# A change to a kernel

A Trainium2 kernel in raw Bass for eight cores. Each change is traced through the code before it is run; then its result is given, and at the end why.

## The inputs

From the reference program:

~~~python
kernel_name = 'mk_seq_preln_d1_jaxref_1024_f6c294'
def setup_inputs(seed: int = 0):
    np.random.seed(seed)
    _w = jnp.asarray
    def _L0_attn_setup():
        import jax, jax.numpy as jnp
        import numpy as np
        B, S, D, G = (2, 2048, 1024, 8)
        key = jax.random.key(seed)
        ks = jax.random.split(key, 7)
        w = 0.02
        return {'hidden_states': jax.random.normal(ks[0], (B, S, D), jnp.float32), 'Wq': jax.random.normal(ks[1], (D, D), jnp.float32) * w, 'bq': jax.random.normal(ks[2], (D,), jnp.float32) * w, 'Wk': jax.random.normal(ks[3], (D, D), jnp.float32) * w, 'bk': jax.random.normal(ks[4], (D,), jnp.float32) * w, 'Wv': jax.random.normal(ks[5], (D, D), jnp.float32) * w, 'bv': jax.random.normal(ks[6], (D,), jnp.float32) * w}
    _L0_attn_in = _L0_attn_setup()
    def _L0_ffn_setup():
        import jax, jax.numpy as jnp
        import numpy as np
        DIM = 1024
        def _reference_tuple_inner(x, W_r, W_k, W_v, mu_r, mu_k):
            B, T, C = x.shape
            x_prev = jnp.concatenate([jnp.zeros((B, 1, C), x.dtype), x[:, :-1, :]], axis=1)
            xr = mu_r * x + (1.0 - mu_r) * x_prev
            xk = mu_k * x + (1.0 - mu_k) * x_prev
            r = jax.nn.sigmoid(jnp.einsum('btc,dc->btd', xr, W_r))
            k = jnp.einsum('btc,dc->btd', xk, W_k)
            k_act = jnp.square(jax.nn.relu(k))
            out = r * jnp.einsum('btc,dc->btd', k_act, W_v)
            new_state = x[:, -1, :]
            return (out, new_state)
        key = jax.random.key(seed)
        ks = jax.random.split(key, 6)
        B, T, C = (8, 2048, DIM)
        x = jax.random.normal(ks[0], (B, T, C), dtype=jnp.float32)
        s = 1.0 / np.sqrt(C)
        W_r = jax.random.uniform(ks[1], (C, C), jnp.float32, -s, s)
        W_k = jax.random.uniform(ks[2], (C, C), jnp.float32, -s, s)
        W_v = jax.random.uniform(ks[3], (C, C), jnp.float32, -s, s)
        mu_r = jax.random.uniform(ks[4], (C,), jnp.float32)
        mu_k = jax.random.uniform(ks[5], (C,), jnp.float32)
        return {'x': x, 'W_r': W_r, 'W_k': W_k, 'W_v': W_v, 'mu_r': mu_r, 'mu_k': mu_k}
    _L0_ffn_in = _L0_ffn_setup()
    _d = {
        "L0_attn_hidden_states": _L0_attn_in["hidden_states"],
        "L0_attn_Wq": _L0_attn_in["Wq"],
        "L0_attn_bq": _L0_attn_in["bq"],
        "L0_attn_Wk": _L0_attn_in["Wk"],
        "L0_attn_bk": _L0_attn_in["bk"],
        "L0_attn_Wv": _L0_attn_in["Wv"],
        "L0_attn_bv": _L0_attn_in["bv"],
        "L0_ffn_W_r": _L0_ffn_in["W_r"],
        "L0_ffn_W_k": _L0_ffn_in["W_k"],
        "L0_ffn_W_v": _L0_ffn_in["W_v"],
        "L0_ffn_mu_r": _L0_ffn_in["mu_r"],
        "L0_ffn_mu_k": _L0_ffn_in["mu_k"],
    }
    _x0 = _d["L0_attn_hidden_states"]
    _d["L0_attn_hidden_states"] = jax.random.normal(jax.random.fold_in(jax.random.key(seed), 1), (4, 4096, 1024), dtype=_x0.dtype)
    del _x0
    return _d
~~~

## The kernel

This version passes the check below. Parts that the changes do not touch are left out, as marked.

~~~python
import numpy as np
import ml_dtypes
import concourse.bass as bass
import concourse.mybir as mybir
from concourse.bass_utils import run_bass_kernel_spmd
F32 = mybir.dt.float32
BF16 = mybir.dt.bfloat16
I32 = mybir.dt.int32
AF = mybir.ActivationFunctionType
OP = mybir.AluOpType
AX = mybir.AxisListType
D = 1024
T = 4096
NH = 8
EPS = 1e-5
W = 228
NSL = 9
NQ = W * NSL
GW = NH * W
NBLK = 4
KPB = 8
SEGS = NBLK * NSL
NIT = SEGS * KPB
NB = NIT // 4
F0 = (NBLK - 1) * NSL
NCH = 5
CW = 2 * W
XW = CW + 1
LAG = 10
RING = 6
SCORE_LIMIT = 60.0 * 32.0
BASE = 16512
CONST_BYTES = 4096
KV0 = BASE + CONST_BYTES
WK0 = KV0 + 65536
WV0 = WK0 + 16384
XNT0 = WV0 + 16384
# ... lines 38 to 47 left out
EG0 = CXO0 + 7296
MT0 = EG0 + 43776
assert MT0 + 912 <= 229376
def unit_plan():
    after = {}
    early = [("V", c, p) for c in (0, 1) for p in range(4)]
    early += [("Q", c, p) for c in (2, 3) for p in range(4)]
    early += [("K", c, p) for c in (2, 3) for p in range(4)]
    early += [("V", c, p) for c in (2, 3) for p in range(4)]
    for n, u in enumerate(early):
        after[2 * n + 1] = u
    for blk in (1, 2):
        c0 = 2 * blk + 2
        late = [(kind, c, p) for kind in "KV" for c in (c0, c0 + 1) for p in range(4)]
# ... lines 62 to 70 stand in the diff
    x_h = nc.dram_tensor("x", [T, D], F32, kind="ExternalInput")
    wq_h = nc.dram_tensor("wq", [256, 4096], F32, kind="ExternalInput")
    wk_h = nc.dram_tensor("wk", [256, 4096], F32, kind="ExternalInput")
    wv_h = nc.dram_tensor("wv", [256, 4096], F32, kind="ExternalInput")
    wf_h = [nc.dram_tensor(n, [D, D], F32, kind="ExternalInput") for n in ("wkT", "wrT", "wvT")]
    cvec_h = nc.dram_tensor("cvec", [128, 40], F32, kind="ExternalInput")
    bv_h = nc.dram_tensor("bvrow", [1, D], F32, kind="ExternalInput")
    ident_h = nc.dram_tensor("ident", [128, 128], BF16, kind="ExternalInput")
# ... lines 79 to 85 stand in the diff
        return nc.alloc_sbuf_tensor_at(name, [128, cols], dt, offset=off)
    c0 = [BASE]
    def const(name, cols, dt):
        size = cols * (2 if dt == BF16 else 4)
        t = at(name, cols, dt, c0[0])
        c0[0] += (size + 31) // 32 * 32
        assert c0[0] <= KV0
# ... lines 93 to 97 left out
    cvec = const("cvecsb", 40, F32)
# ... lines 99 to 114 left out
    kT = [at("kT%d" % i, NH * 1024, BF16, KV0 + 32768 * i) for i in range(2)]
    vN = [at("vN%d" % i, KPB * D, BF16, KV0 + 32768 * i + 16384) for i in range(2)]
    wk = at("wk", 8 * D, BF16, WK0)
    wv = at("wv", 8 * D, BF16, WV0)
    wq = at("wq", 8 * D, BF16, KV0 + 49152)
# ... lines 120 to 126 stand in the diff
    den = [at("den%d" % i, 4 * W, F32, DEN0 + 3648 * i) for i in range(2)]
    d1 = at("d1", 16 * W, BF16, D10)
    cxo = at("cxo", GW, F32, CXO0)
    eg = [at("eg%d" % i, 2 * GW, BF16, EG0 + 7296 * i) for i in range(RING)]
    mtree = at("mtree", W, F32, MT0)
    xs = [at("xs%d" % i, D, F32, A0 + 4096 * i) for i in range(8)]
    gram = [at("gram%d" % i, D, BF16, A0 + 16384 + 2048 * i) for i in range(2)]
# ... lines 134 to 144 stand in the diff
    diff = at("diff", 8 * CW, BF16, KV0 + 16 * CW)
    xk = at("xk", 8 * CW, BF16, KV0 + 32 * CW)
    xnm = at("xnm", 8 * XW, BF16, KV0 + 48 * CW)
    assert 64 * CW <= A0 - XNT0 and 48 * CW + 16 * XW <= 32768
    wvT = at("wvTs", 8 * D, BF16, KV0 + 32768)
    xr = at("xr", 8 * CW, BF16, QSL0)
    rsg = at("rsg", 8 * CW, BF16, DEN0)
    kact = at("kact", 8 * CW, BF16, D10)
    go = [at("go%d" % i, 2 * CW, F32, EG0 + 8 * CW * i) for i in range(4)]
    ps = nc.alloc_psum_tensor("ps", [128, 4096], F32)
    def bank(i, n=512):
        return ps[:, i * 512:i * 512 + n]
    def bank16(i):
        return ps[:, i * 512:(i + 1) * 512].bitcast(BF16)
    def ap(t, off, dims):
        return bass.AP(t, off, [[t.shape[1], 128]] + dims)
    def psap(off, dims):
        return bass.AP(ps, off, [[4096, 128]] + dims)
    def sem(name):
        return nc.alloc_semaphore("k_" + name)
    d_cst, d_bv, d_mini = sem("d_cst"), sem("d_bv"), sem("d_mini")
    d_xs = [sem("d_xs%d" % i) for i in range(8)]
# ... lines 167 to 177 stand in the diff
    d_of = sem("d_of")
    s_one, s_bn, s_mv, s_ve, s_rs = sem("ones"), sem("bn"), sem("mv"), sem("veps"), sem("rstd")
    s_xn, s_wd, s_wa = sem("xn"), sem("wcastd"), sem("wcasta")
    s_lv, s_ra = sem("lnvar"), sem("rstda")
    s_bz, s_fr, s_pw, s_flag = sem("bvz"), sem("fr"), sem("pow"), sem("flag")
    s_fill, s_dr, s_half = sem("filled"), sem("drained"), sem("halffilled")
    s_qh, s_qc = sem("queryhalf"), sem("querycopy")
    s_cx, s_gd = sem("ctx"), sem("guard")
    s_d1, s_d2, s_dn, s_ln, s_rc = sem("d1"), sem("d2"), sem("den"), sem("ln"), sem("recip")
    s_pr, s_ea, s_ed = sem("prob"), sem("evact"), sem("evdve")
    s_xq, s_tr, s_st, s_sc, s_m2, s_va = (sem("xsquare"), sem("tree"), sem("sums"), sem("sumcopy"), sem("meansq"),
                                          sem("variance"))
    s_l2, s_r2, s_xc, s_c0, s_mu, s_h0 = (sem("lnvar2"), sem("rstd2"), sem("centred"), sem("column0"), sem("normed"),
                                          sem("halo"))
    s_df, s_mk, s_mr = sem("diff"), sem("mixk"), sem("mixr")
    s_ku, s_ru, s_vu = sem("kunit"), sem("runit"), sem("vunit")
    s_rl, s_sq, s_sg, s_tm, s_fin = sem("relu"), sem("square"), sem("sigm"), sem("gated"), sem("fin")
    start = [("T", t) for t in range(4)] + [("K", 0, 0), ("K", 0, 1)] + [("T", t) for t in range(4, 9)]
# ... lines 196 to 198 left out
    after = unit_plan()
    stream = list(start)
    for n in range(NIT):
        stream += [("S", n, 0), ("S", n, 1)] + ([after[n]] if n in after else [])
        if n == N_SUMS:
            stream.append(("ST",))
    use = {key: u for u, key in enumerate(stream)}
    pair_no = {key: k for k, key in enumerate(key for key in stream if key[0] in "KQV" and len(key) == 3)}
    last_of_chunk = {}
    for key in stream:
        if key[0] in "KQV" and len(key) == 3:
            last_of_chunk[key[1]] = use[key]
    norm_at, stats_at, root_at = {}, {}, {}
    for c, pair in PREP.items():
        for half, p in enumerate(pair):
            if p is None:
                continue
            stats_at[p], root_at[p + 1], norm_at[p + 2] = [4 * c + 2 * half], [4 * c + 2 * half], [4 * c + 2 * half]
    slices = [[0]] + [[2 * c - 1, 2 * c] for c in range(1, NCH)]
    width = [W * len(sl) for sl in slices]
    loaded = [16 * sum(len(sl) for sl in slices[:c + 1]) for c in range(NCH)]
    units = [("A", 1, 0), ("A", 1, 1)] + [("K", 0, d) for d in range(8)]
    units += [("R", 0, d) for d in range(8)] + [("V", 0, d) for d in range(8)]
    for c in range(1, NCH):
        units += [("K", c, d) for d in range(8)] + [("R", c, d) for d in range(2)]
        units += [("A", c + 1, h) for h in range(2)] if c + 1 < NCH else []
        units += [("R", c, d) for d in range(2, 8)] + [("V", c, d) for d in range(8)]
    unit_bank = {key: (u % 4 if u < 10 else (u - 8) % 8) for u, key in enumerate(units)}
# ... lines 227 to 230 left out
    def bank_free(e, key):
        prior = bank_prior[key]
        if prior is None:
            if unit_bank[key] < 4:
                e.wait_ge(s_dr, len(stream))
            else:
                e.wait_ge(s_ea, SEGS)
                e.wait_ge(s_ed, SEGS)
# ... lines 239 to 242 left out
        elif prior[0] == "V":
            e.wait_ge(s_tm, 8 * prior[1] + prior[2] + 1)
# ... lines 245 to 248 left out
    def pe_program(e):
        def begin(key):
            u = use[key]
            if u >= 2:
                e.wait_ge(s_dr, u - 1)
            return 2 * (u % 2)
        def turn(t):
# ... lines 256 to 263 left out
            r.then_inc(s_fill, 1)
# ... lines 265 to 268 left out
        def inputs_ready(c):
            if c < 2:
                e.wait_ge(s_dr, use["T", 4 * c + 3] + 1)
# ... lines 272 to 292 left out
        def pair(kind, c, p):
# ... lines 294 to 296 left out
            unit(kind, c, 2 * p + 1, b + 1).then_inc(s_fill, 1)
        def mini_queries():
            b = begin(("QM",))
            e.wait_ge(s_dr, use["T", 8] + 1)
# ... lines 301 to 306 left out
            r.then_inc(s_fill, 1)
        def grams(a):
# ... lines 309 to 311 left out
            for i in range(8):
                o = b * 512 + i * 128
                for cj in range(8):
                    part = w[:, cj * D + i * 128:cj * D + i * 128 + 128]
                    r = e.matmul(ps[:, o:o + 128], part, part, start=(i % 4 == 0 and cj == 0),
                                 stop=(i % 4 == 3 and cj == 7), skip_group_check=True)
            r.then_inc(s_fill, 1)
        def gram_squares(a):
            b = begin(("GG", a))
            e.wait_ge(s_dr, use["G", a] + 1)
            for i in range(8):
                o = b * 512 + i * 128
                part = gram[a][:, i * 128:i * 128 + 128]
                r = e.matmul(ps[:, o:o + 128], part, part, start=(i % 4 == 0), stop=(i % 4 == 3),
                             skip_group_check=True)
            r.then_inc(s_fill, 1)
        def sum_squares():
            b = begin(("O",))
            e.wait_ge(s_fr, 4)
            e.matmul(bank(b, 32), ones[:], fr[:], start=True, stop=True).then_inc(s_fill, 1)
# ... lines 332 to 344 left out
        def scores(n, hf):
# ... lines 346 to 348 left out
            if hf == 0 and kk == 0:
                if s < 2:
                    e.wait_ge(s_qc, 8)
                else:
                    e.wait_ge(d_ql[s % 2], 16 * (s // 2))
                if s % NSL == 0:
                    e.wait_ge(s_dr, use["K", 2 * blk + 1, 3] + 1)
# ... lines 356 to 359 left out
            r.then_inc(s_fill, 1)
        def ctx(m, hf):
            s, kk = m // KPB, m % KPB
            blk = s // NSL
            src = eg[(m // 2) % RING]
            e.wait_ge(s_pr, m // 2 + 1)
            if s % NSL == 0 and hf == 0:
                e.wait_ge(s_dr, use["V", 2 * blk + kk // 4, kk % 4] + 1)
# ... lines 368 to 377 left out
            r.then_inc(s_cx, 1)
        def first_sums():
# ... lines 380 to 383 left out
            r.then_inc(s_fill, 1)
        for n in range(NIT):
# ... lines 386 to 403 left out
            if n in after:
                pair(*after[n])
            if n == N_SUMS:
                first_sums()
        def sums(c, h):
            bank_free(e, ("A", c, h))
            e.wait_ge(s_tr, 6 * c + (6 if h == 0 else 3))
            e.matmul(fbank(("A", c, h), width[c]), ones[:], srhs[:, h * CW:h * CW + width[c]],
                     start=True, stop=True).then_inc(s_st, 1)
        def product(key, w, xin):
            for cj in range(8):
                r = e.matmul(fbank(key, width[key[1]]), w[:, cj * D + key[2] * 128:cj * D + key[2] * 128 + 128],
                             xin[:, cj * CW:cj * CW + width[key[1]]], start=(cj == 0), stop=(cj == 7))
# ... lines 417 to 429 stand in the diff
        def v_u(c, d):
            if c == 0 and d == 0:
                e.wait_ge(d_fl[2], 16)
            e.wait_ge(s_sq, 8 * c + 8)
            bank_free(e, ("V", c, d))
            product(("V", c, d), wvT, kact).then_inc(s_vu, 1)
        for m in range(NIT - LAG, NIT):
            ctx(m, 0)
            ctx(m, 1)
            if m == NIT - 7:
# ... lines 440 to 443 left out
            if m == NIT - 5:
# ... lines 445 to 450 left out
        for c in range(1, NCH):
            for d in range(8):
                k_u(c, d)
            for d in range(8):
                r_u(c, d)
                if d == 1 and c + 1 < NCH:
# ... lines 457 to 460 left out
    def act_program(e):
        def cast(k):
            w = (wk, wq, wv)[k // 2]
            e.wait_ge(d_w[k], 16)
            e.activation(ap(w, 4 * D + (k % 2) * 512, [[D, 4], [1, 512]]),
                         ap(stage[k], 4 * 512, [[512, 4], [1, 512]]), AF.Copy).then_inc(s_wa, 1)
        def drain_of(key):
            u = use[key]
            e.wait_ge(s_fill, u + 1)
            return 2 * (u % 2)
# ... lines 471 to 478 stand in the diff
                h, o = (c // 2) % 2, ((c % 2) * 4 + i // 2) * D + (i % 2) * 512
# ... lines 480 to 489 stand in the diff
            r = unit_evict(kind, c, 2 * p, b)
            if kind == "Q":
                r.then_inc(s_qh, 1)
            drain_of((kind, c, p))
            unit_evict(kind, c, 2 * p + 1, b + 1).then_inc(s_dr, 1)
        cast_after = {("T", 3): 0, ("T", 8): 1, ("K", 0, 3): 2, ("K", 1, 3): 3, ("Q", 0, 1): 4, ("Q", 0, 3): 5}
# ... lines 496 to 499 left out
        for key in start:
            if key[0] == "T":
                b, t = drain_of(key), key[1]
                if t == 8:
                    e.activation(xq4[:], bank16(b)[:, 0:128], AF.Copy).then_inc(s_dr, 1)
                else:
                    e.activation(ap(xnT[t // 4], (t % 4) * 128, [[512, 8], [1, 128]]), bank16(b)[:, 0:1024],
                                 AF.Copy).then_inc(s_dr, 1)
            elif key[0] == "G":
                b = drain_of(key)
                e.activation(gram[key[1]][:], ps[:, b * 512:b * 512 + 1024], AF.Copy).then_inc(s_dr, 1)
            elif key[0] == "GG":
                b = drain_of(key)
                e.activation(gsq[key[1]][:], ps[:, b * 512:b * 512 + 1024], AF.Square).then_inc(s_dr, 1)
            elif key[0] == "O":
                b = drain_of(key)
                e.activation(frs[:], bank(b, 32), AF.Copy).then_inc(s_dr, 1)
            elif key[0] == "QM":
                b = drain_of(key)
                for i in range(8):
                    r = e.activation(qsm[:, i * 4:i * 4 + 4], ps[:, b * 512 + i * 4:b * 512 + i * 4 + 4],
                                     AF.Identity, bias=cvec[:, i:i + 1])
                r.then_inc(s_dr, 1)
            else:
                pair_evict(*key)
            if key in cast_after:
                cast(cast_after[key])
        def square_x1(c):
            e.wait_ge(d_x1, loaded[c])
# ... lines 529 to 535 stand in the diff
            for h in range(2):
                e.wait_ge(s_st, 2 * (c - 1) + h + 1)
                e.activation(stc[:, h * CW:h * CW + width[c]], fbank(("A", c, h), width[c]), AF.Copy,
                             scale=1.0 / D).then_inc(s_sc, 1)
        def root_var(c):
            var, root = stc[:, CW:CW + width[c]], srhs[:, CW:CW + width[c]]
            e.wait_ge(s_va, c + 1)
            e.activation(var, var, AF.Ln, bias=epsb[:, 0:1]).then_inc(s_l2, 1)
            e.wait_ge(s_l2, c + 1)
            e.activation(root, var, AF.Exp, scale=-0.5).then_inc(s_r2, 1)
        def relu(c, d):
# ... lines 547 to 551 left out
            e.activation(kact[:, d * CW:d * CW + width[c]], fbank(("K", c, d), width[c]), AF.Relu).then_inc(s_rl, 1)
        def square(c, d):
            part = kact[:, d * CW:d * CW + width[c]]
            e.wait_ge(s_rl, 8 * c + d + 1)
            e.activation(part, part, AF.Square).then_inc(s_sq, 1)
        def sigm(c, d):
            e.wait_ge(s_ru, 8 * c + d + 1)
            if c:
                e.wait_ge(s_tm, 8 * c)
            else:
                e.wait_ge(s_rc, NB)
            e.activation(rsg[:, d * CW:d * CW + width[c]], fbank(("R", c, d), width[c]),
                         AF.Sigmoid).then_inc(s_sg, 1)
        def attention(safe):
            def exps(n, hf):
                u = use["S", n, hf]
                o = (n % 2) * GW + hf * 4 * W
                e.wait_ge(s_fill, u + 1)
                if safe:
                    e.wait_ge(s_gd, 2 * n + 2)
# ... lines 572 to 579 stand in the diff
                e.activation(eg[(n // 2) % RING][:, o:o + 4 * W], psap((u % 2) * 1024, [[512, 2], [1, 2 * W]]),
                             AF.Exp, scale=1.0 / 32.0).then_inc(s_dr, 1)
            def log_den(b):
                e.wait_ge(s_dn, b + 1)
# ... lines 584 to 589 left out
            def evacuate(s):
                e.wait_ge(s_cx, 2 * (KPB * s + KPB - 1) + 1)
                if 0 < s <= NSL:
                    e.wait_ge(d_cx, 16 * s)
                elif s:
                    e.wait_ge(d_ca, 16 * (s - NSL))
                e.activation(cxo[:, 0:4 * W], psap(2048, [[512, 2], [1, 2 * W]]), AF.Copy).then_inc(s_ea, 1)
            def roots(t):
                k = (t - 10) // 2
                e.wait_ge(s_mv, t + 3)
                e.activation(veps[:, 0:2], ap(mv, 2 * (t % 4) + 1, [[2, 2]]), AF.Ln,
                             bias=epsb[:, 0:1]).then_inc(s_lv, 1)
                e.wait_ge(s_lv, k + 1)
                e.activation(rstd[:, t % 4:t % 4 + 2], veps[:, 0:2], AF.Exp, scale=-0.5).then_inc(s_ra, 1)
            for n in range(NIT):
# ... lines 605 to 623 left out
                if n == N_SUMS:
                    drain = drain_of(("ST",))
                    e.activation(ap(stc, 0, [[CW, 2], [1, W]]), psap(drain * 512, [[512, 2], [1, W]]), AF.Copy,
                                 scale=1.0 / D).then_inc(s_dr, 1)
# ... lines 628 to 664 left out
    def dve_program(e):
        def stats(src, n, rows=128):
            sl = n % 4
            a, b = bn12[0:rows, sl * 12:sl * 12 + 6], bn12[0:rows, sl * 12 + 6:sl * 12 + 12]
            e.bn_stats(a, src[0:rows, 0:512]).then_inc(s_bn, 1)
            e.bn_stats(b, src[0:rows, 512:1024]).then_inc(s_bn, 1)
            e.wait_ge(s_bn, 2 * n + 2)
        def aggr(n, sl, rows=128):
            s4 = n % 4
            e.bn_aggr(mv[0:rows, sl * 2:sl * 2 + 2], bn12[0:rows, s4 * 12:s4 * 12 + 12]).then_inc(s_mv, 1)
        def norm(dst, src, sl, rows=128):
            e.tensor_scalar(dst[0:rows, :], src[0:rows, :], mv[0:rows, sl * 2:sl * 2 + 1],
                            rstd[0:rows, sl:sl + 1], op0=OP.subtract, op1=OP.mult).then_inc(s_xn, 1)
# ... lines 678 to 688 left out
        def first_norm(t):
            e.wait_ge(s_rs, t + 1)
            if t >= 2:
                e.wait_ge(s_dr, use["T", t - 2] + 1)
# ... lines 693 to 715 left out
        e.wait_ge(s_dr, use["T", 6] + 1)
# ... lines 717 to 720 left out
        e.tensor_tensor(fr[:, 16:24], cvec[:, 8:16], cvec[:, 8:16], op=OP.mult).then_inc(s_fr, 1)
        e.tensor_tensor(fr[:, 24:32], cvec[:, 0:8], cvec[:, 0:8], op=OP.mult).then_inc(s_fr, 1)
# ... lines 723 to 726 left out
        e.tensor_tensor(xt[1][:], xt[1][:], bvhi[:], op=OP.subtract).then_inc(s_bz, 1)
        e.tensor_scalar(bvz[:], bvhi[:], identf[:, 0:1], None, op0=OP.mult).then_inc(s_bz, 1)
        e.wait_ge(s_bz, 3)
        e.scalar_tensor_tensor(bvz[:], xt[1][:], identf[:, 1:2], bvz[:], op0=OP.mult, op1=OP.add).then_inc(s_bz, 1)
        def copy_query(i):
            if i % 2 == 0:
# ... lines 733 to 739 stand in the diff
        for i in range(4, 8):
            copy_query(i)
        cast(5)
        for k in range(2):
# ... lines 744 to 746 left out
        for k in range(2):
            e.wait_ge(s_rs, 10 + k)
            e.wait_ge(s_dr, use["T", 8 - k] + 1)
            norm(xn[k], xt[k], k)
        for a in range(2):
            e.wait_ge(s_dr, use["GG", a] + 1)
            e.tensor_reduce(fr[:, 8 * a:8 * a + 8], ap(gsq[a], 0, [[128, 8], [1, 128]]), axis=AX.X,
                            op=OP.add).then_inc(s_fr, 1)
        e.wait_ge(s_pw, 1)
        e.scalar_tensor_tensor(bnd[:, 0:16], frp[:, 0:16], 32.0, frp[:, 16:32],
                               op0=OP.mult, op1=OP.add).then_inc(s_fr, 1)
        e.wait_ge(s_fr, 5)
        e.tensor_tensor(bnd[:, 16:24], bnd[:, 0:8], bnd[:, 8:16], op=OP.mult).then_inc(s_fr, 1)
        e.wait_ge(s_fr, 6)
        e.tensor_reduce(bnd[:, 24:25], bnd[:, 16:24], axis=AX.X, op=OP.max).then_inc(s_fr, 1)
        e.wait_ge(s_fr, 7)
        e.tensor_scalar(flag[:, 0:1], bnd[:, 24:25], SCORE_LIMIT, None, op0=OP.is_gt).then_inc(s_flag, 1)
        def level(dst, a, b):
            e.tensor_tensor(dst, a, b, op=OP.add).then_inc(s_tr, 1)
        def square_tree(c):
            w = width[c]
            e.wait_ge(s_xq, c + 1)
            level(ap(xsq, 0, [[CW, 4], [1, w]]), ap(xsq, 0, [[CW, 4], [1, w]]), ap(xsq, 4 * CW, [[CW, 4], [1, w]]))
            e.wait_ge(s_tr, 6 * c + 1)
            level(ap(xsq, 0, [[CW, 2], [1, w]]), ap(xsq, 0, [[CW, 2], [1, w]]), ap(xsq, 2 * CW, [[CW, 2], [1, w]]))
            e.wait_ge(s_tr, 6 * c + 2)
            if c:
                e.wait_ge(s_mu, c)
            level(srhs[:, CW:CW + w], xsq[:, 0:w], xsq[:, CW:CW + w])
        def sum_tree(c):
# ... lines 777 to 783 stand in the diff
            level(srhs[:, 0:w], xsq[:, 0:w], xsq[:, CW:CW + w])
        def variance(c):
            w = width[c]
            if c:
                e.wait_ge(s_sc, 2 * c)
            else:
                e.wait_ge(s_dr, use["ST",] + 1)
            e.tensor_tensor(srhs[:, 0:w], stc[:, 0:w], stc[:, 0:w], op=OP.mult).then_inc(s_m2, 1)
            e.wait_ge(s_m2, c + 1)
            e.tensor_tensor(stc[:, CW:CW + w], stc[:, CW:CW + w], srhs[:, 0:w], op=OP.subtract).then_inc(s_va, 1)
# ... lines 794 to 800 stand in the diff
            if c == 0:
                e.memset(col0, 0.0).then_inc(s_c0, 1)
            else:
                e.wait_ge(s_mr, c)
                e.tensor_copy(col0, ap(xnm, width[c - 1], [[XW, 8]])).then_inc(s_c0, 1)
            e.wait_ge(s_c0, c + 1)
            e.wait_ge(s_r2, c + 1)
            e.wait_ge(s_xc, c + 1)
            e.tensor_tensor(ap(xnm, 1, [[XW, 8], [1, w]]), ap(xsq, 0, [[CW, 8], [1, w]]),
                            ap(srhs, CW, [[0, 8], [1, w]]), op=OP.mult).then_inc(s_mu, 1)
        def differ(c):
            w = width[c]
            e.wait_ge(s_mu, c + 1)
            if c == 0:
                row0 = ap(xnm, 1, [[XW, 8]])
                e.tensor_scalar(row0, row0, cvec[:, 32:33], None, op0=OP.mult).then_inc(s_h0, 1)
                e.wait_ge(s_h0, 1)
            e.tensor_tensor(ap(diff, 0, [[CW, 8], [1, w]]), ap(xnm, 1, [[XW, 8], [1, w]]),
                            ap(xnm, 0, [[XW, 8], [1, w]]), op=OP.subtract).then_inc(s_df, 1)
# ... lines 820 to 829 left out
        def mix_r(c):
            w = width[c]
# ... lines 832 to 834 left out
            else:
                e.wait_ge(s_fill, use["S", NIT - 1, 1] + 1)
            for g in range(8):
                r = e.scalar_tensor_tensor(xr[:, g * CW:g * CW + w], diff[:, g * CW:g * CW + w], cvec[:, 16 + g:17 + g],
                                           xnm[:, g * XW:g * XW + w], op0=OP.mult, op1=OP.add)
            r.then_inc(s_mr, 1)
        def gate(c, d):
            n = len(slices[c])
            e.wait_ge(s_vu, 8 * c + d + 1)
            e.wait_ge(s_sg, 8 * c + d + 1)
            if c:
                e.wait_ge(d_oa[d // 2], 16 * c)
# ... lines 847 to 856 stand in the diff
                e.wait_ge(s_fill, use["S", n, 1] + 1)
                if n:
                    e.wait_ge(s_gd, 2 * n)
                e.tensor_reduce(mtree[:], psap(0, [[1, W], [512, 4], [W, 2]]), axis=AX.XY,
                                op=OP.max).then_inc(s_gd, 1)
                e.wait_ge(s_gd, 2 * n + 1)
                e.tensor_tensor(both, both, ap(mtree, 0, [[0, 4], [0, 2], [1, W]]),
                                op=OP.subtract).then_inc(s_gd, 1)
            def sum1(b, h):
                q = 2 * b + h
                src = eg[q % RING]
                e.wait_ge(s_dr, use["S", 2 * q + 1, 1] + 1)
                if b:
                    e.wait_ge(s_dn, b)
                e.tensor_tensor(d1[:, h * 8 * W:(h + 1) * 8 * W], ap(src, 0, [[GW, 2], [1, 4 * W]]),
                                ap(src, 4 * W, [[GW, 2], [1, 4 * W]]), op=OP.add).then_inc(s_d1, 1)
            def sum23(b):
                e.wait_ge(s_d1, 2 * b + 2)
                e.tensor_tensor(ap(d1, 0, [[4 * W, 4], [1, 2 * W]]), ap(d1, 0, [[4 * W, 4], [1, 2 * W]]),
                                ap(d1, 2 * W, [[4 * W, 4], [1, 2 * W]]), op=OP.add).then_inc(s_d2, 1)
# ... lines 877 to 879 left out
                e.tensor_tensor(den[b % 2][:], ap(d1, 0, [[4 * W, 4], [1, W]]),
                                ap(d1, W, [[4 * W, 4], [1, W]]), op=OP.add).then_inc(s_dn, 1)
            def scale(b, h):
                q = 2 * b + h
                dst = ap(eg[q % RING], 0, [[GW, 2], [W, 8], [1, W]])
                e.wait_ge(s_rc, b + 1)
                e.tensor_tensor(dst, dst, ap(rr[b % 2], h * 2 * W, [[W, 2], [0, 8], [1, W]]),
                                op=OP.mult).then_inc(s_pr, 1)
            def evacuate(s):
                e.wait_ge(s_cx, 2 * (KPB * s + KPB - 1) + 2)
                if 0 < s <= NSL:
                    e.wait_ge(d_cx, 16 * s)
                elif s:
                    e.wait_ge(d_ca, 16 * (s - NSL))
                e.tensor_copy(cxo[:, 4 * W:8 * W], psap(3072, [[512, 2], [1, 2 * W]])).then_inc(s_ed, 1)
# ... lines 895 to 946 left out
        def channel_mix():
# ... lines 948 to 950 left out
            e.wait_ge(s_cx, 2 * NIT)
            e.wait_ge(d_ca, 16 * (SEGS - 1 - NSL))
            e.tensor_copy(cxo[:, 4 * W:8 * W], psap(3072, [[512, 2], [1, 2 * W]])).then_inc(s_ed, 1)
            normed(1)
            differ(1)
            for c in range(NCH):
                if c:
                    mix_r(c)
                    if c + 1 < NCH:
                        square_tree(c + 1)
                        sum_tree(c + 1)
                        variance(c + 1)
                        centre(c + 1)
                        normed(c + 1)
# ... lines 965 to 972 stand in the diff
        over = e.alloc_register("over_vector")
        e.reg_load(over, flag[0:1, 0:1])
        with e.If_eq(over, 0):
# ... lines 976 to 980 left out
    def pool_program(e):
        def rstd_of(k, n, sl, rows=128):
            e.wait_ge(s_mv, n + 1)
            e.tensor_scalar(veps[0:rows, sl:sl + 1], mv[0:rows, sl * 2 + 1:sl * 2 + 2], EPS, None,
                            op0=OP.add).then_inc(s_ve, 1)
            e.wait_ge(s_ve, k + 1)
            e.tensor_tensor(rstd[0:rows, sl:sl + 1], veps[0:rows, sl:sl + 1], mhalf[0:rows, 0:1],
                            op=OP.pow).then_inc(s_rs, 1)
# ... lines 989 to 992 left out
        for k in range(2):
            rstd_of(9 + k, 9 + k, k)
        e.wait_ge(s_dr, use["O",] + 1)
# ... lines 996 to 1002 stand in the diff
            e.wait_ge(s_ea, s + 1)
            e.wait_ge(s_ed, s + 1)
            if s == NSL:
# ... lines 1006 to 1038 stand in the diff
            if k >= 4:
                e.wait_ge(s_wd, k - 3)
                e.wait_ge(s_wa, k - 3)
            e.dma_start(stage[k][:], w.ap()[(k % 2) * 128:(k % 2) * 128 + 128, :]).then_inc(d_w[k], 16)
# ... lines 1043 to 1046 left out
        def turn_x(t):
            c = t // 4
            e.wait_ge(s_xn, t + 2)
            if t % 4 == 0:
# ... lines 1051 to 1102 stand in the diff
            e.dma_start(xs[t][:], x_rows[t * 128:(t + 1) * 128, :]).then_inc(d_xs[t], 16)
        load_half(0)
        for t in range(4, 8):
            e.dma_start(xs[t][:], x_rows[t * 128:(t + 1) * 128, :]).then_inc(d_xs[t], 16)
# ... lines 1107 to 1110 left out
        e.dma_start(xt[1][:], bass.AP(bv_h, 0, [[0, 128], [1, D]])).then_inc(d_bv, 16)
        load_half(4)
        load_half(5)
        e.wait_ge(s_xn, 9)
        load_x(8)
# ... lines 1116 to 1124 stand in the diff
        turn_x(9)
        for n in range(NIT):
            for t in norm_at.get(n, []):
                turn_x(t)
                turn_x(t + 1)
                if t + 2 < 32:
# ... lines 1131 to 1157 stand in the diff
        def _(e):
            sp_program(e)
        @block.gpsimd
        def _(e):
# ... lines 1162 to 1172 left out
def _in_maps(inputs):
# ... lines 1174 to 1178 left out
    cvec = np.zeros((128, 40), dtype=f32)
# ... lines 1180 to 1214 left out
~~~

## The check

Each version is built for the chip and then run in the instruction-level simulator with its race detector on. The run must end, and the outputs must be finite and agree with the reference within bounds. A version can fail by a data race, a semaphore race, a deadlock, NaN or inf, wrong values, a read of memory that it has not written, or a refusal by the build. The simulator fills memory that was never written with NaN and refuses most reads of bytes that still belong to an earlier tile.

## Change 1, to the kernel above

~~~diff
--- before.py
+++ after.py
@@ -62,9 +62,11 @@
         for n, u in enumerate(late):
             after[72 * blk + 4 * n + 1] = u
     return after
-N_LOAD, N_SQUARE, N_TREE, N_SUMS, N_VAR, N_ROOT = 238, 242, (243, 245), 250, 251, 254
+N_LOAD, N_SQUARE, N_TREE, N_SUMS, N_VAR, N_ROOT = 230, 242, (243, 245), 250, 251, 254
+N_STORE = 246
 N_CENTRE, N_NORM, N_DIFF, N_MIXK, N_LOAD1 = 255, 259, 263, (267, 271), 266
-N_SQUARE1, N_TREE1 = 277, (281, 285)
+N_SQUARE1, N_TREE1 = 280, (282, 286)
+N_WK, N_WR = (180, 184, 188, 192), (208, 212, 216, 220)
 PREP = {2: (None, 8), 3: (14, 19), 4: (56, 60), 5: (66, 78), 6: (123, 129), 7: (139, 147)}
 def build_nc():
     nc = bass.Bass("TRN2", target_bir_lowering=False)
@@ -79,7 +81,8 @@
     identf_h = nc.dram_tensor("identf", [128, 128], F32, kind="ExternalInput")
     xres_h = nc.dram_tensor("xres", [128, NSL * GW], F32, kind="ExternalInput")
     out_h = nc.dram_tensor("out", [128, NSL * GW], F32, kind="ExternalOutput")
-    qd = nc.dram_tensor("qd", [128, NH * NQ], BF16)
+    qd = nc.dram_tensor("qd", [128, NSL * GW], BF16)
+    ctxd = nc.dram_tensor("ctxd", [128, NSL * GW], F32)
     wfd = [nc.dram_tensor("wfd%d" % i, [D, D], BF16) for i in range(3)]
     x_rows = x_h.ap()
     def at(name, cols, dt, off):
@@ -120,7 +123,7 @@
     xnT = [at("xnT%d" % i, 8 * 512, BF16, XNT0 + 8192 * i) for i in range(2)]
     xn = [at("xn%d" % i, D, BF16, XN0 + 2048 * i) for i in range(2)]
     xt = [at("xt%d" % i, D, F32, XT0 + 4096 * i) for i in range(2)]
-    qst = [at("qst%d" % i, 512, BF16, KV0 + 32768 + 1024 * i) for i in range(16)]
+    qst = at("qst", 16 * 512, BF16, KV0 + 32768)
     bvz = at("bvz", D, BF16, BVZ0)
     qsl = at("qsl", 2 * GW, BF16, QSL0)
     rr = [at("rr%d" % i, 4 * W, BF16, RR0 + 1824 * i) for i in range(2)]
@@ -134,11 +137,11 @@
     gsq = [at("gsq%d" % i, D, F32, A0 + 24576 + 4096 * i) for i in range(2)]
     stage = [at("stage%d" % i, 8 * 512, F32, o) for i, o in enumerate(
         (EG0, EG0 + 16384, KV0 + 32768, KV0 + 16384, EG0, EG0 + 16384))]
-    qse = [at("qse%d" % i, 512, BF16, EG0 + 32768 + 1024 * i) for i in range(8)]
+    qse = at("qse", 8 * 512, BF16, EG0 + 32768)
     bvhi = at("bvhi", D, BF16, EG0 + 40960)
     wkT = at("wkTs", 8 * D, BF16, WK0)
     wrT = at("wrTs", 8 * D, BF16, WV0)
-    x1 = at("x1", 8 * CW, F32, XNT0)
+    x1 = [at("x1_%d" % c, 8 * CW, F32, o) for c, o in enumerate((XNT0, XNT0, EG0 + 32 * CW, EG0 + 64 * CW, XNT0))]
     xsq = at("xsq", 8 * CW, F32, XNT0 + 32 * CW)
     srhs = at("srhs", 2 * CW, F32, KV0)
     stc = at("stc", 2 * CW, F32, KV0 + 8 * CW)
@@ -167,11 +170,11 @@
     d_w = [sem("d_w%d" % i) for i in range(6)]
     d_x = [sem("d_x%d" % i) for i in range(2)]
     d_tr = [sem("d_tr%d" % i) for i in range(2)]
-    d_qe = [sem("d_qe%d" % i) for i in range(8)]
+    d_qe = [sem("d_qe%d" % i) for i in range(4)]
     d_qt = [sem("d_qt%d" % i) for i in range(2)]
     d_qm = sem("d_qm")
     d_ql = [sem("d_ql%d" % i) for i in range(2)]
-    d_cx, d_ca, d_in, d_x1 = sem("d_cx"), sem("d_ca"), sem("d_in"), sem("d_xload")
+    d_cx, d_ca, d_xr, d_x1, d_o1 = sem("d_cx"), sem("d_ca"), sem("d_xr"), sem("d_xload"), sem("d_o1")
     d_wf = [sem("d_wf%d" % i) for i in range(3)]
     d_fl = [sem("d_fl%d" % i) for i in range(3)]
     d_oa = [sem("d_oa%d" % i) for i in range(4)]
@@ -417,13 +420,13 @@
             return r
         def k_u(c, d):
             if c == 0 and d == 0:
-                e.wait_ge(d_fl[0], 16)
+                e.wait_ge(d_fl[0], 64)
             e.wait_ge(s_mk, c + 1)
             bank_free(e, ("K", c, d))
             product(("K", c, d), wkT, xk).then_inc(s_ku, 1)
         def r_u(c, d):
             if c == 0 and d == 0:
-                e.wait_ge(d_fl[1], 16)
+                e.wait_ge(d_fl[1], 64)
             e.wait_ge(s_mr, c + 1)
             bank_free(e, ("R", c, d))
             product(("R", c, d), wrT, xr).then_inc(s_ru, 1)
@@ -471,8 +474,8 @@
         def unit_evict(kind, c, i, b):
             if kind == "K":
                 if c == 2 and i == 0:
-                    e.wait_ge(d_qt[0], 128)
-                    e.wait_ge(d_qt[1], 128)
+                    e.wait_ge(d_qt[0], 192)
+                    e.wait_ge(d_qt[1], 192)
                 h, o = (c // 2) % 2, i * 1024 + (c % 2) * 512
                 return e.activation(kT[h][:, o:o + 512], bank(b), AF.Identity, bias=cvec[:, 8 + i:9 + i])
             if kind == "V":
@@ -480,10 +483,11 @@
                 return e.activation(vN[h][:, o:o + 512], bank(b), AF.Copy)
             if c < 2:
                 if c == 1:
-                    e.wait_ge(d_qe[i], 16)
+                    e.wait_ge(d_qe[i // 2], 48)
                     e.wait_ge(s_qc, i + 1)
-                return e.activation(qse[i][:], bank(b), AF.Identity, bias=cvec[:, i:i + 1])
-            return e.activation(qst[8 * (c - 2) + i][:], bank(b), AF.Identity, bias=cvec[:, i:i + 1])
+                return e.activation(qse[:, i * 512:(i + 1) * 512], bank(b), AF.Identity, bias=cvec[:, i:i + 1])
+            o = (8 * (c - 2) + i) * 512
+            return e.activation(qst[:, o:o + 512], bank(b), AF.Identity, bias=cvec[:, i:i + 1])
         def pair_evict(kind, c, p):
             b = 2 * (use[kind, c, p] % 2)
             e.wait_ge(s_half, pair_no[kind, c, p] + 1)
@@ -529,7 +533,7 @@
             if c:
                 e.wait_ge(s_mu, c)
             view = [[CW, 8], [1, width[c]]]
-            e.activation(ap(xsq, 0, view), ap(x1, 0, view), AF.Square).then_inc(s_xq, 1)
+            e.activation(ap(xsq, 0, view), ap(x1[c], 0, view), AF.Square).then_inc(s_xq, 1)
         def copy_sums(c):
             e.wait_ge(s_xc, c)
             e.wait_ge(s_mu, c)
@@ -572,8 +576,8 @@
                 if n == 0:
                     e.wait_ge(s_wd, 6)
                 elif n == 8:
-                    for i in range(8):
-                        e.wait_ge(d_qe[i], 32)
+                    for p in range(4):
+                        e.wait_ge(d_qe[p], 96)
                     e.wait_ge(s_bz, 4)
                 if n >= 2 * RING:
                     e.wait_ge(s_cx, 2 * (n - 2 * RING) + 2)
@@ -733,7 +737,7 @@
                 e.wait_ge(s_qh, i // 2 + 1)
             else:
                 e.wait_ge(s_dr, use["Q", 0, i // 2] + 1)
-            e.tensor_copy(ap(qsl, i * W, [[GW, 2], [1, W]]), ap(qse[i], 0, [[W, 2], [1, W]])).then_inc(s_qc, 1)
+            e.tensor_copy(ap(qsl, i * W, [[GW, 2], [1, W]]), ap(qse, i * 512, [[W, 2], [1, W]])).then_inc(s_qc, 1)
         for i in range(4):
             copy_query(i)
         cast(4)
@@ -777,7 +781,7 @@
             w = width[c]
             e.wait_ge(d_x1, loaded[c])
             e.wait_ge(s_tr, 6 * c + 3)
-            level(ap(xsq, 0, [[CW, 4], [1, w]]), ap(x1, 0, [[CW, 4], [1, w]]), ap(x1, 4 * CW, [[CW, 4], [1, w]]))
+            level(ap(xsq, 0, [[CW, 4], [1, w]]), ap(x1[c], 0, [[CW, 4], [1, w]]), ap(x1[c], 4 * CW, [[CW, 4], [1, w]]))
             e.wait_ge(s_tr, 6 * c + 4)
             level(ap(xsq, 0, [[CW, 2], [1, w]]), ap(xsq, 0, [[CW, 2], [1, w]]), ap(xsq, 2 * CW, [[CW, 2], [1, w]]))
             e.wait_ge(s_tr, 6 * c + 5)
@@ -794,7 +798,7 @@
         def centre(c):
             view = [[CW, 8], [1, width[c]]]
             e.wait_ge(s_tr, 6 * c + 6)
-            e.tensor_tensor(ap(xsq, 0, view), ap(x1, 0, view), ap(stc, 0, [[0, 8], [1, width[c]]]),
+            e.tensor_tensor(ap(xsq, 0, view), ap(x1[c], 0, view), ap(stc, 0, [[0, 8], [1, width[c]]]),
                             op=OP.subtract).then_inc(s_xc, 1)
         def normed(c):
             w, col0 = width[c], ap(xnm, 0, [[XW, 8]])
@@ -847,10 +851,10 @@
             e.tensor_tensor(ap(go[d // 2], (d % 2) * W, [[2 * W, n], [1, W]]),
                             psap(unit_bank["V", c, d] * 512, [[W, n], [1, W]]),
                             ap(rsg, d * CW, [[W, n], [1, W]]), op=OP.mult).then_inc(s_tm, 1)
-        def add_last(d):
-            c, part = NCH - 1, ap(go[d // 2], (d % 2) * W, [[2 * W, 2], [1, W]])
+        def add_x1(c, d):
+            part = ap(go[d // 2], (d % 2) * W, [[2 * W, 2], [1, W]])
             e.wait_ge(s_tm, 8 * c + d + 1)
-            e.tensor_tensor(part, part, ap(x1, d * CW, [[W, 2], [1, W]]), op=OP.add).then_inc(s_fin, 1)
+            e.tensor_tensor(part, part, ap(x1[c], d * CW, [[W, 2], [1, W]]), op=OP.add).then_inc(s_fin, 1)
         def attention(safe):
             def guard(n):
                 both = psap(0, [[512, 4], [W, 2], [1, W]])
@@ -965,8 +969,8 @@
                         differ(c + 1)
                 for d in range(8):
                     gate(c, d)
-                    if c == NCH - 1:
-                        add_last(d)
+                    if c:
+                        add_x1(c, d)
                     if c + 1 < NCH and d < 4:
                         mix_k(c + 1, (2 * d, 2 * d + 1))
         e.wait_ge(s_flag, 1)
@@ -996,7 +1000,7 @@
         e.tensor_tensor(frp[:], frs[:], expo[:], op=OP.pow).then_inc(s_pw, 1)
         e.wait_ge(s_dr, use["QM",] + 1)
         with nc.allow_non_contiguous_dma(reason="eight bytes a head, once"):
-            e.dma_start(bass.AP(qd, 2048, [[NH * NQ, 128], [NQ, 8], [1, 4]]),
+            e.dma_start(bass.AP(qd, (NSL - 1) * GW + W - 4, [[NSL * GW, 128], [W, 8], [1, 4]]),
                         ap(qsm, 0, [[4, 8], [1, 4]])).then_inc(d_qm, 16)
         def add_ctx(s):
             sl = s % NSL
@@ -1006,33 +1010,35 @@
                 e.wait_ge(d_cx, 16 * NSL)
             else:
                 e.wait_ge(d_ca, 16 * (s - NSL))
-            if s >= F0:
-                e.wait_ge(d_in, 16 * (s - F0 + 1))
-            e.dma_start(out_h.ap()[:, sl * GW:(sl + 1) * GW], cxo[:], accum_op=OP.add).then_inc(d_ca, 16)
-        def add_rows(f):
-            if f:
-                e.wait_ge(d_in, 16 * f)
-            e.dma_start(out_h.ap()[:, f * GW:(f + 1) * GW], xres_h.ap()[:, f * GW:(f + 1) * GW],
-                        accum_op=OP.add).then_inc(d_in, 16)
-        def add_out(c, k):
-            sl = slices[c]
-            e.wait_ge(s_tm, 8 * c + 2 * k + 2)
-            e.dma_start(bass.AP(out_h, sl[0] * GW + 2 * k * W, [[NSL * GW, 128], [GW, len(sl)], [1, 2 * W]]),
-                        ap(go[k], 0, [[2 * W, len(sl)], [1, 2 * W]]), accum_op=OP.add).then_inc(d_oa[k], 16)
+            e.dma_start(ctxd.ap()[:, sl * GW:(sl + 1) * GW], cxo[:], accum_op=OP.add).then_inc(d_ca, 16)
+        def add_rest(c):
+            e.wait_ge(d_xr, loaded[c])
+            e.wait_ge(d_ca, 16 * (F0 - NSL + slices[c][-1] + 1))
+            for k, sl in enumerate(slices[c]):
+                e.dma_start(ap(x1[c], k * W, [[CW, 8], [1, W]]), bass.AP(ctxd, sl * GW, [[NSL * GW, 128], [W, 8], [1, W]]),
+                            accum_op=OP.add).then_inc(d_x1, 16)
+        def add_out(k):
+            e.wait_ge(s_tm, 2 * k + 2)
+            e.wait_ge(d_o1, 16)
+            e.dma_start(out_h.ap()[:, 2 * k * W:2 * k * W + 2 * W], go[k][:, 0:2 * W],
+                        accum_op=OP.add).then_inc(d_oa[k], 16)
         for s in range(NSL, SEGS):
             add_ctx(s)
             if s < NSL + 12:
                 wi, r4 = (s - NSL) // 4, (s - NSL) % 4
                 e.dma_start(wfd[wi].ap()[r4 * 256:(r4 + 1) * 256, :],
                             wf_h[wi].ap()[r4 * 256:(r4 + 1) * 256, :]).then_inc(d_wf[wi], 16)
-            if 2 * NSL < s <= 3 * NSL:
-                add_rows(s - 2 * NSL - 1)
-        for c in range(NCH - 1):
-            for k in range(4):
-                add_out(c, k)
-        e.wait_ge(d_ca, 16 * (SEGS - NSL))
+            if s == F0 + 1:
+                add_rest(0)
+            if s == F0 + 5:
+                add_rest(1)
+        add_rest(2)
         for k in range(4):
-            e.wait_ge(d_oa[k], 16 * (NCH - 1))
+            add_out(k)
+        add_rest(3)
+        add_rest(4)
+        for k in range(4):
+            e.wait_ge(d_oa[k], 16)
     def sp_program(e):
         def load_half(k):
             w = (wk_h, wq_h, wv_h)[k // 2]
@@ -1051,52 +1057,65 @@
                 e.wait_ge(s_fill, last_of_chunk[c - 2] + 1)
             e.dma_start_transpose(ap(xnT[c % 2], (t % 4) * 128, [[512, 8], [1, 128]]),
                                   xn[t % 2][:]).then_inc(d_tr[c % 2], 16)
-        def store_q(c, i):
-            if i % 2 == 0:
-                e.wait_ge(s_qh, 4 * c + i // 2 + 1)
-            else:
-                e.wait_ge(s_dr, use["Q", c, i // 2] + 1)
-            src = qse[i] if c < 2 else qst[8 * (c - 2) + i]
-            e.dma_start(bass.AP(qd, i * NQ + c * 512, [[NH * NQ, 128], [1, 512]]),
-                        src[:]).then_inc(d_qe[i] if c < 2 else d_qt[c - 2], 16)
+        def store_q(c, p):
+            e.wait_ge(s_dr, use["Q", c, p] + 1)
+            src, o = (qse, 2 * p * 512) if c < 2 else (qst, (8 * (c - 2) + 2 * p) * 512)
+            for sl in range(512 * c // W, (512 * c + 511) // W + 1):
+                lo, hi = max(sl * W, 512 * c), min(sl * W + W, 512 * c + 512)
+                e.dma_start(bass.AP(qd, sl * GW + 2 * p * W + lo - sl * W, [[NSL * GW, 128], [W, 2], [1, hi - lo]]),
+                            ap(src, o + lo - 512 * c, [[512, 2], [1, hi - lo]])
+                            ).then_inc(d_qe[p] if c < 2 else d_qt[c - 2], 16)
         def load_q(s):
             sl = s % NSL
             if s < NSL:
                 c = min(3, (sl * W + W - 1) // 512)
                 if c < 2:
-                    for i in range(8):
-                        e.wait_ge(d_qe[i], 16 * (c + 1))
+                    for p in range(4):
+                        e.wait_ge(d_qe[p], 48 * (c + 1))
                 else:
                     for k in range(c - 1):
-                        e.wait_ge(d_qt[k], 128)
+                        e.wait_ge(d_qt[k], 192)
                 if s == NSL - 1:
                     e.wait_ge(d_qm, 16)
             if s >= 2:
                 e.wait_ge(s_fill, use["S", KPB * (s - 2) + KPB - 1, 1] + 1)
-            e.dma_start(qsl[:, (s % 2) * GW:(s % 2) * GW + GW], bass.AP(qd, sl * W, [[NH * NQ, 128], [NQ, 8], [1, W]])
-                        ).then_inc(d_ql[s % 2], 16)
+            e.dma_start(qsl[:, (s % 2) * GW:(s % 2) * GW + GW], qd.ap()[:, sl * GW:(sl + 1) * GW]).then_inc(d_ql[s % 2], 16)
         def store_ctx(s):
             e.wait_ge(s_ea, s + 1)
             e.wait_ge(s_ed, s + 1)
-            e.dma_start(out_h.ap()[:, s * GW:(s + 1) * GW], cxo[:]).then_inc(d_cx, 16)
-        def load_x1(c):
+            e.dma_start(ctxd.ap()[:, s * GW:(s + 1) * GW], cxo[:]).then_inc(d_cx, 16)
+        def load_rest(c):
             if c == 0:
                 e.wait_ge(s_fill, last_of_chunk[7] + 1)
                 e.wait_ge(s_xn, 33)
-            else:
-                e.wait_ge(s_xc, c)
-            e.wait_ge(d_ca, 16 * (F0 - NSL + slices[c][-1] + 1))
+            elif c == 1:
+                e.wait_ge(s_xc, 1)
+                e.wait_ge(d_o1, 16)
+            elif c < 4:
+                e.wait_ge(s_cx, 2 * NIT)
+            else:
+                e.wait_ge(s_fin, 8)
             for k, sl in enumerate(slices[c]):
-                e.dma_start(ap(x1, k * W, [[CW, 8], [1, W]]), bass.AP(out_h, sl * GW, [[NSL * GW, 128], [W, 8], [1, W]])
-                            ).then_inc(d_x1, 16)
+                e.dma_start(ap(x1[c], k * W, [[CW, 8], [1, W]]), bass.AP(xres_h, sl * GW, [[NSL * GW, 128], [W, 8], [1, W]])
+                            ).then_inc(d_xr, 16)
+        def store_first():
+            e.wait_ge(d_x1, loaded[0])
+            e.dma_start(bass.AP(out_h, 0, [[NSL * GW, 128], [W, 8], [1, W]]),
+                        ap(x1[0], 0, [[CW, 8], [1, W]])).then_inc(d_o1, 16)
+        def store_out(c, k):
+            sl = slices[c]
+            e.wait_ge(s_fin, 8 * (c - 1) + 2 * k + 2)
+            e.dma_start(bass.AP(out_h, sl[0] * GW + 2 * k * W, [[NSL * GW, 128], [GW, 2], [1, 2 * W]]),
+                        ap(go[k], 0, [[2 * W, 2], [1, 2 * W]])).then_inc(d_oa[k], 16)
         def store_last(d):
-            e.wait_ge(s_fin, d + 1)
+            e.wait_ge(s_fin, 8 * (NCH - 2) + d + 1)
             e.dma_start(bass.AP(out_h, slices[-1][0] * GW + d * W, [[NSL * GW, 128], [GW, 2], [1, W]]),
                         ap(go[d // 2], (d % 2) * W, [[2 * W, 2], [1, W]])).then_inc(d_of, 16)
-        def load_wf(wi, dst):
+        def load_wf(wi, dst, r4, count=1):
             e.wait_ge(d_wf[wi], 64)
-            e.dma_start(ap(dst, 0, [[D, 8], [1, D]]),
-                        wfd[wi].ap().rearrange("(cj p) d -> p cj d", p=128)).then_inc(d_fl[wi], 16)
+            e.dma_start(ap(dst, 2 * r4 * D, [[D, 2 * count], [1, D]]),
+                        wfd[wi].ap()[r4 * 256:(r4 + count) * 256, :].rearrange("(cj p) d -> p cj d", p=128)
+                        ).then_inc(d_fl[wi], 16)
         for dst, src in ((cvec, cvec_h), (ident, ident_h), (identf, identf_h)):
             e.dma_start(dst[:], src.ap()).then_inc(d_cst, 16)
         for t in range(4):
@@ -1116,9 +1135,9 @@
         e.wait_ge(s_bz, 4)
         load_x(9)
         for c in range(2):
-            for i in range(8):
-                store_q(c, i)
-                if c == 1 and i == 1:
+            for p in range(4):
+                store_q(c, p)
+                if c == 1 and p == 0:
                     load_x(10)
                     load_x(11)
         turn_x(8)
@@ -1131,27 +1150,38 @@
                     load_x(t + 2)
                     load_x(t + 3)
             if n in after and after[n][0] == "Q":
-                for i in (0, 1):
-                    store_q(after[n][1], 2 * after[n][2] + i)
+                store_q(after[n][1], after[n][2])
             s = n // KPB
             if n % KPB == KPB - 1 and s + 2 < SEGS:
                 load_q(s + 2)
             m = n - LAG
             if m >= 0 and m % KPB == KPB - 1 and m // KPB < NSL:
                 store_ctx(m // KPB)
-            if n == 224:
-                load_wf(0, wkT)
-                load_wf(1, wrT)
+            if n in N_WK:
+                e.wait_ge(s_fill, use["K", 7, 3] + 1)
+                load_wf(0, wkT, N_WK.index(n))
+            if n in N_WR:
+                e.wait_ge(s_fill, last_of_chunk[7] + 1)
+                load_wf(1, wrT, N_WR.index(n))
             if n == N_LOAD:
-                load_x1(0)
+                load_rest(0)
+            if n == N_STORE:
+                store_first()
             if n == N_LOAD1:
-                load_x1(1)
+                load_rest(1)
         e.wait_ge(s_fill, use["S", NIT - 1, 1] + 1)
-        load_wf(2, wvT)
-        for c in range(2, NCH):
-            load_x1(c)
+        load_wf(2, wvT, 0, 4)
+        load_rest(2)
+        load_rest(3)
+        for c in range(1, NCH - 1):
+            for k in range(4):
+                store_out(c, k)
+            if c == 1:
+                load_rest(4)
         for d in range(8):
             store_last(d)
+        for k in range(4):
+            e.wait_ge(d_oa[k], 16 * (NCH - 1))
         e.wait_ge(d_of, 128)
     with nc.Block() as block:
         @block.sync
~~~

### Trace

1. Hunks in order.
 - Constants: `N_LOAD` 238→230, `N_SQUARE1` 277→280, trees (282, 286); new `N_STORE`, `N_WK`, `N_WR`.
 - DRAM: `qd` becomes slice-major [128, 9·1824]; new `ctxd`.
 - SBUF: `qst` and `qse` become single tensors; `x1` becomes five views.
 - Semaphores: `d_qe` goes from 8 to 4; `d_in` goes; `d_xr` and `d_o1` come.
 - PE: `d_fl[0]`, `d_fl[1]` waits 16→64.
 - ACT: `d_qt` 192, `d_qe` 48/96, and `square_x1` reads `x1[c]`.
 - DVE: `sum_tree` and centre read `x1[c]`; `add_x1` runs for every c≥1.
 - Pool: the context accumulates into `ctxd`; `add_rest` accumulates `ctxd` into `x1[c]`; `add_out` only for c=0.
 - SP: `store_q` by pair, `load_q` contiguous, `load_rest`, `store_first`, `store_out`, split `load_wf`.

2. Do the query counts fit? W=228, GW=1824. For c=0, columns 0–511 touch slices 0, 1, 2; c=1 (512–1023) touches 2, 3, 4; c=2 touches 4, 5, 6; c=3 touches 6, 7, 8. Each is three DMAs, 48 per pair, and 4·48=192 for `d_qt`. The mini query goes to slice 8, column W-4=224, which is 2048−1824. All agree.

3. Can the `d_qe[p]` wait of 48 be met by a mix? The chunk-1 store waits `use["Q", c, p]+1`, an eviction that itself waited `d_qe[i // 2]` at 48. Chunk-1 increments therefore come after the first 48. Slice 4 straddles chunks 1 and 2 and waits only `d_qt[0]`, but `load_q(2)` waited for 96 earlier on the same SP stream. Closed.

4. Does SP stall itself on `d_qt`? The Q pairs of chunk 2 sit at n=17, 19, 21, 23 and chunk 3 at 25–31. At n=23 `store_q` precedes `load_q(4)`, which waits for 192. At n=39 `load_q(6)` comes after n=31. The K(2,0) eviction belongs to n=33. No cycle.

5. Feed-forward weights. K(7,3) is `after[173]`, and V(7,3) is `after[205]`. `load_wf(0, ...)` starts at n=180 and `load_wf(1, ...)` at 208, each with a fill wait. Four DMAs of 16 give 64, matching `k_u` and `r_u`. `wvT` is one DMA with count 4, and `v_u` still waits 16. The destination offset 2·r4·D with two rows of D covers 256 source rows. Consistent.

6. `x1` placement. CW=456, so a view takes 14592 bytes. `go` fills EG0+0..14592, `x1[2]` EG0+14592..29184, `x1[3]` EG0+29184..43776, and `MT0` is at +43776. They are disjoint. Loads 2 and 3 wait `s_cx` 2·NIT=576, after the last read of any `eg` slot. `x1[1]` reuses `x1[0]` after `s_xc` 1 and `d_o1` 16, which cover centre and the store. `x1[4]` reuses `x1[1]` after `s_fin` 8, the last `add_x1(1, d)`.

7. Context and first slice. `store_ctx` writes `ctxd` slices 0–8; `add_ctx` waits `d_cx` 144, then `d_ca` one step at a time. `add_rest(0)` is issued after `add_ctx(28)`, whose segment ends at m=231, n=241. `N_SQUARE` is 242 and `N_STORE` 246. The ACT lines placing the evacuation of segment 28 against the square are left out, so a stall there cannot be judged. `add_rest(1)` follows s=32, near n=273, before 280.

8. Output stores. `add_out` waits `d_o1`, so slice 0 is written before it is accumulated. `d_oa[k]` takes 16 from Pool for c=0 and 16 each from SP for c=1, 2, 3, total 64; the final wait is 16·4. Each next store follows `s_fin`, which follows a gate that waited the previous `d_oa`. Ordered. Progress holds too: `load_rest(4)` needs `s_fin` 8, issued after the `store_out(1, k)` calls, and DVE reaches those gates with chunk 2 only.

9. `d_xr`: which increments can meet each wait? `loaded` is [16, 48, 80, 112, 144]. `add_rest(2)` executes `e.wait_ge(d_xr, loaded[c])`, that is 80. SP issues `load_rest(2)` (two DMAs, to 80) and then directly `load_rest(3)` (two more, to 112). Both take the branch `elif c < 4: e.wait_ge(s_cx, 2 * NIT)`, so the second has no wait beyond one already met. Four DMAs are in flight on one semaphore that stands at 48.
 Is load 1 finished by then? `add_rest(1)` waits 48 on Pool before `add_ctx(33)`, which gates evacuations through `d_ca`, so that part appears closed.
 For the 80: the removed code had `e.wait_ge(s_xc, c)` for each load, holding chunk c until chunk c−1 was consumed. That ordering is gone here. Is same-queue order enough? The Trainium skill's page on DMA bandwidth and descriptors says completion is not FIFO per issuing engine and that two DMAs in flight sharing a semaphore can satisfy a count early. The 80 can be made of partial increments of loads 2 and 3. Then the accumulate into `x1[2]` may start while the plain load is still writing it. This one does not close.

10. `d_x1` likewise. `square_x1(2)` and `sum_tree(2)` wait 80. Pool runs `add_rest(2)`, then four `add_out`, then `add_rest(3)`. The `add_out` waits are `s_tm` up to 8 and `d_o1` 16. The eight chunk-0 gates come before `square_tree(2)` on DVE, so `s_tm` 8 does not show that `d_x1` reached 80. `add_rest(3)` can therefore add to `d_x1` while `add_rest(2)` is still landing, if its `d_xr` 112 is in. A second wait of the same kind.
 The 112 for chunk 3 has it too: `add_rest(4)` depends on `load_rest(4)`, hence on `s_fin` 8, which DVE reaches before its chunk-3 reads.

11. Remaining operands. `add_rest` accumulates from Pool, which is the engine that may accumulate during DMA, into SBUF with element steps only in later dims. `add_x1` is an SBUF `tensor_tensor` on `go` and `x1[c]`, full partitions. Nothing illegal.

12. Weighing. Layout, counts and overlays agree; the unseen ACT placement is a minor doubt. The met-first fault is the wait `d_xr` ≥ 80, with loads 2 and 3 in flight together and no wait between them; it exists in the program order on every schedule. The data overlap behind it is a consequence only on some timings. The expected report is a semaphore race around `d_xr`, or failing that `d_x1`. The doubt is whether the detector treats same-queue DMAs as ordered.

Verdict before the run: it fails with a semaphore race (chance of passing: 17 in 100).

### Result

The version failed with a semaphore race.

~~~text
SemaphoreRace: Pool (I-706) waits for semaphore $132 k_d_xr >= 80, which can be met by SP (I-475) (incremented it to 64), SP (I-476) (incremented it to 80) and also by SP (I-478) (incremented it to 96), SP (I-479) (incremented it to 112): on hardware the wait may pass after either.
~~~

## Why change 1 failed

Another version passed the same check. Against the failing version (the hunks that bear on the fault; 5 others are left out):

~~~diff
--- before.py
+++ after.py
@@ -174,10 +174,13 @@
     d_qt = [sem("d_qt%d" % i) for i in range(2)]
     d_qm = sem("d_qm")
     d_ql = [sem("d_ql%d" % i) for i in range(2)]
-    d_cx, d_ca, d_xr, d_x1, d_o1 = sem("d_cx"), sem("d_ca"), sem("d_xr"), sem("d_xload"), sem("d_o1")
+    d_cx, d_ca, d_o1 = sem("d_cx"), sem("d_ca"), sem("d_o1")
+    d_xr = [sem("d_xr%d" % i) for i in range(2)]
+    d_x1 = [sem("d_xload%d" % i) for i in range(2)]
     d_wf = [sem("d_wf%d" % i) for i in range(3)]
     d_fl = [sem("d_fl%d" % i) for i in range(3)]
     d_oa = [sem("d_oa%d" % i) for i in range(4)]
+    d_o0 = [sem("d_o0_%d" % i) for i in range(4)]
     d_of = sem("d_of")
     s_one, s_bn, s_mv, s_ve, s_rs = sem("ones"), sem("bn"), sem("mv"), sem("veps"), sem("rstd")
     s_xn, s_wd, s_wa = sem("xn"), sem("wcastd"), sem("wcasta")
@@ -219,7 +222,7 @@
             stats_at[p], root_at[p + 1], norm_at[p + 2] = [4 * c + 2 * half], [4 * c + 2 * half], [4 * c + 2 * half]
     slices = [[0]] + [[2 * c - 1, 2 * c] for c in range(1, NCH)]
     width = [W * len(sl) for sl in slices]
-    loaded = [16 * sum(len(sl) for sl in slices[:c + 1]) for c in range(NCH)]
+    loaded = [16 * sum(len(sl) for sl in slices[c % 2:c + 1:2]) for c in range(NCH)]
     units = [("A", 1, 0), ("A", 1, 1)] + [("K", 0, d) for d in range(8)]
     units += [("R", 0, d) for d in range(8)] + [("V", 0, d) for d in range(8)]
     for c in range(1, NCH):
@@ -1012,16 +1017,16 @@
                 e.wait_ge(d_ca, 16 * (s - NSL))
             e.dma_start(ctxd.ap()[:, sl * GW:(sl + 1) * GW], cxo[:], accum_op=OP.add).then_inc(d_ca, 16)
         def add_rest(c):
-            e.wait_ge(d_xr, loaded[c])
+            e.wait_ge(d_xr[c % 2], loaded[c])
             e.wait_ge(d_ca, 16 * (F0 - NSL + slices[c][-1] + 1))
             for k, sl in enumerate(slices[c]):
                 e.dma_start(ap(x1[c], k * W, [[CW, 8], [1, W]]), bass.AP(ctxd, sl * GW, [[NSL * GW, 128], [W, 8], [1, W]]),
-                            accum_op=OP.add).then_inc(d_x1, 16)
+                            accum_op=OP.add).then_inc(d_x1[c % 2], 16)
         def add_out(k):
             e.wait_ge(s_tm, 2 * k + 2)
             e.wait_ge(d_o1, 16)
             e.dma_start(out_h.ap()[:, 2 * k * W:2 * k * W + 2 * W], go[k][:, 0:2 * W],
-                        accum_op=OP.add).then_inc(d_oa[k], 16)
+                        accum_op=OP.add).then_inc(d_o0[k], 16)
         for s in range(NSL, SEGS):
             add_ctx(s)
             if s < NSL + 12:
@@ -1097,9 +1102,9 @@
                 e.wait_ge(s_fin, 8)
             for k, sl in enumerate(slices[c]):
                 e.dma_start(ap(x1[c], k * W, [[CW, 8], [1, W]]), bass.AP(xres_h, sl * GW, [[NSL * GW, 128], [W, 8], [1, W]])
-                            ).then_inc(d_xr, 16)
+                            ).then_inc(d_xr[c % 2], 16)
         def store_first():
-            e.wait_ge(d_x1, loaded[0])
+            e.wait_ge(d_x1[0], loaded[0])
             e.dma_start(bass.AP(out_h, 0, [[NSL * GW, 128], [W, 8], [1, W]]),
                         ap(x1[0], 0, [[CW, 8], [1, W]])).then_inc(d_o1, 16)
         def store_out(c, k):
~~~

SP issues `load_rest(2)` and then `load_rest(3)`. For both, the only wait is `e.wait_ge(s_cx, 2 * NIT)`, so the second is held by nothing new. Each issues two loads that add 16 to the one `d_xr`, which stands at 48 after chunks 0 and 1. Chunk 2 takes it to 64 and 80 (I-475, I-476), chunk 3 to 96 and 112 (I-478, I-479). Pool's `e.wait_ge(d_xr, loaded[c])` in `add_rest(2)` waits for 80, which increments of either chunk can supply.

In the starting kernel `e.wait_ge(s_xc, c)` held each load of c ≥ 1 until the preceding chunk was centred.

The repair splits `d_xr` by `c % 2` and recounts `loaded` as 16, 32, 48, 64, 80. Chunks 2 and 3 then count apart. Chunk 4 shares with chunk 2, but its load waits `s_fin` 8. DVE reaches that only after `square_tree(2)` and `sum_tree(2)`, hence after `add_rest(2)`. This cures the fault.

The rule, from the message and the DMA skill page, is that two DMAs in flight on one semaphore let a wait for the first one's count pass early. A chip can be harmed (not run): `add_rest(2)` could accumulate into `x1[2]` while the plain load still writes it, and the page says such a write can be lost.

The trace in hindsight. The forecast was right; step 9 decided it, with 80 and 112 as in the message and 48 as its count of 64 after one load implies. One small false statement in step 9: the removed code had `s_xc` "for each load"; it held only c ≥ 1, while chunk 0 waited on `s_fill` and `s_xn`.

Step 10's second race, on `d_x1`, follows from the printed code but was not reported; the passing version splits that semaphore too, so it lacks it.

The result settles step 12's doubt for this wait: the increments of loads 2 and 3 on `d_xr`, from the same SP queue, count as unordered. Step 7's ACT placement and step 9's "appears closed" for chunk 1 rested on left-out lines; the printed hunks of the passing version leave that placement alone, and it passed.

To carry over. When a change replaces a per-chunk wait before a load with one that several chunks share, check whether two loads can then be in flight on one DMA semaphore while a reader waits for the first one's count.
